# Handling of the short last edge group in the gather, window-sum and node-part steps of all three edge passes

A Trainium2 kernel in raw Bass, reviewed for correctness before it was run.

## The reference

~~~python
import numpy as np
import jax
import jax.numpy as jnp
def _softmax(x, axis=-1):
    return jax.nn.softmax(x, axis=axis)
def _gelu(x):
    return jax.nn.gelu(x, approximate=True)
def _silu(x):
    return jax.nn.silu(x)
def _sigmoid(x):
    return jax.nn.sigmoid(x)
def _layernorm(x, axis=-1, eps=1e-05):
    m = jnp.mean(x, axis=axis, keepdims=True)
    v = jnp.var(x, axis=axis, keepdims=True)
    return (x - m) / jnp.sqrt(v + eps)
def _scatter_add(tgt, idx, src, axis=0):
    return tgt.at[idx].add(src)
def _segment_sum(src, seg, n):
    return jax.ops.segment_sum(src, seg, n)
kernel_name = 'mk_gnn_resnorm_d2_gnn_r8_b28215'
def setup_inputs(seed: int=0):
    np.random.seed(seed)
    _w = jnp.asarray
    def _rec_inputs():
        import jax
        import jax.numpy as jnp
        _gk = jax.random.key(seed)
        x = -0.0001006 + 1 * jax.random.normal(jax.random.fold_in(_gk, 1), (6250, 96), jnp.float32)
        _s = jax.random.randint(jax.random.fold_in(_gk, 2), (100000,), 0, 6250, jnp.int32)
        _d = jax.random.randint(jax.random.fold_in(_gk, 3), (100000,), 0, 6250, jnp.int32)
        _loop = jnp.arange(6250, dtype=jnp.int32)
        src = jnp.concatenate([_s, _d, _loop])
        dst = jnp.concatenate([_d, _s, _loop])
        _o = jnp.argsort(dst, stable=True)
        src = src[_o]
        dst = dst[_o]
        edge_attr_32 = 0.000196303 + 1.00016 * jax.random.normal(jax.random.fold_in(_gk, 12), (206250, 32), jnp.float32)
        return (x, src, dst, edge_attr_32)
    x, src, dst, edge_attr_32 = _rec_inputs()
    def _L0_gnn_setup():
        import jax, jax.numpy as jnp
        import numpy as np
        N_NODES = 6250
        N_EDGES = 100000
        D_FEAT = 96
        L = 0.5
        key = jax.random.key(seed)
        k1, k2, k3 = jax.random.split(key, 3)
        h = jax.random.normal(k1, (N_NODES, D_FEAT), dtype=jnp.float32)
        src = jax.random.randint(k2, (N_EDGES,), 0, N_NODES, dtype=jnp.int64)
        dst = jax.random.randint(k3, (N_EDGES,), 0, N_NODES, dtype=jnp.int64)
        return {'h': h, 'src': src, 'dst': dst}
    _L0_gnn_all = _L0_gnn_setup()
    _L0_gnn_in = {k: v for k, v in _L0_gnn_all.items() if k in ()}
    del _L0_gnn_all
    def _L1_gnn_setup():
        import jax, jax.numpy as jnp
        import numpy as np
        N, E = (6250, 100000)
        ND, ED = (96, 32)
        def _gelu(x):
            return jax.nn.gelu(x, approximate=False)
        key = jax.random.key(seed)
        ks = jax.random.split(key, 16)
        s = lambda fan_in: 1.0 / np.sqrt(fan_in)
        inp = {'x': jax.random.normal(ks[0], (N, ND), jnp.float32), 'edge_index': jax.random.randint(ks[1], (2, E), 0, N, jnp.int32), 'edge_attr': jax.random.normal(ks[2], (E, ED), jnp.float32), 'mW1': jax.random.uniform(ks[3], (ND + ED, ND), jnp.float32, -s(ND + ED), s(ND + ED)), 'mb1': jnp.zeros((ND,), jnp.float32), 'mW2': jax.random.uniform(ks[4], (ND, ND), jnp.float32, -s(ND), s(ND)), 'mb2': jnp.zeros((ND,), jnp.float32), 'gW1': jax.random.uniform(ks[5], (ND + ED, ND), jnp.float32, -s(ND + ED), s(ND + ED)), 'gb1': jnp.zeros((ND,), jnp.float32), 'gW2': jax.random.uniform(ks[6], (ND, 1), jnp.float32, -s(ND), s(ND)), 'gb2': jnp.zeros((1,), jnp.float32), 'uW1': jax.random.uniform(ks[7], (2 * ND, ND), jnp.float32, -s(2 * ND), s(2 * ND)), 'ub1': jnp.zeros((ND,), jnp.float32), 'uW2': jax.random.uniform(ks[8], (ND, ND), jnp.float32, -s(ND), s(ND)), 'ub2': jnp.zeros((ND,), jnp.float32), 'ln_g': jnp.ones((ND,), jnp.float32), 'ln_b': jnp.zeros((ND,), jnp.float32)}
        return inp
    _L1_gnn_all = _L1_gnn_setup()
    _L1_gnn_in = {k: v for k, v in _L1_gnn_all.items() if k in ('mW1', 'mb1', 'mW2', 'mb2', 'gW1', 'gb1', 'gW2', 'gb2', 'uW1', 'ub1', 'uW2', 'ub2', 'ln_g', 'ln_b')}
    del _L1_gnn_all
    return {'x': x, 'src': src, 'dst': dst, 'edge_attr_32': edge_attr_32, 'L1_gnn_mW1': _L1_gnn_in['mW1'], 'L1_gnn_mb1': _L1_gnn_in['mb1'], 'L1_gnn_mW2': _L1_gnn_in['mW2'], 'L1_gnn_mb2': _L1_gnn_in['mb2'], 'L1_gnn_gW1': _L1_gnn_in['gW1'], 'L1_gnn_gb1': _L1_gnn_in['gb1'], 'L1_gnn_gW2': _L1_gnn_in['gW2'], 'L1_gnn_gb2': _L1_gnn_in['gb2'], 'L1_gnn_uW1': _L1_gnn_in['uW1'], 'L1_gnn_ub1': _L1_gnn_in['ub1'], 'L1_gnn_uW2': _L1_gnn_in['uW2'], 'L1_gnn_ub2': _L1_gnn_in['ub2'], 'L1_gnn_ln_g': _L1_gnn_in['ln_g'], 'L1_gnn_ln_b': _L1_gnn_in['ln_b']}
def reference(x, src, dst, edge_attr_32, L1_gnn_mW1, L1_gnn_mb1, L1_gnn_mW2, L1_gnn_mb2, L1_gnn_gW1, L1_gnn_gb1, L1_gnn_gW2, L1_gnn_gb2, L1_gnn_uW1, L1_gnn_ub1, L1_gnn_uW2, L1_gnn_ub2, L1_gnn_ln_g, L1_gnn_ln_b):
    import jax
    import jax.numpy as jnp
    def _L0_gnn_ref(h, src, dst):
        import jax, jax.numpy as jnp
        import numpy as np
        N_NODES = 6250
        N_EDGES = 100000
        D_FEAT = 96
        L = 0.5
        N = h.shape[0]
        deg = jax.ops.segment_sum(jnp.ones_like(dst, dtype=h.dtype), dst, num_segments=N)
        inv_deg = (1.0 / jnp.maximum(deg, 1.0))[:, None]
        def mean_agg(x):
            msg_sum = jax.ops.segment_sum(x[src], dst, num_segments=N)
            return msg_sum * inv_deg
        neigh1 = mean_agg(h)
        neigh2 = mean_agg(neigh1)
        return L * neigh1 + (1.0 - L) * neigh2
    def _L1_gnn_ref(x, edge_index, edge_attr, mW1, mb1, mW2, mb2, gW1, gb1, gW2, gb2, uW1, ub1, uW2, ub2, ln_g, ln_b):
        import jax, jax.numpy as jnp
        import numpy as np
        N, E = (6250, 100000)
        ND, ED = (96, 32)
        def _gelu(x):
            return jax.nn.gelu(x, approximate=False)
        src, dst = (edge_index[0], edge_index[1])
        edge_input = jnp.concatenate([x[src], edge_attr], axis=-1)
        messages = _gelu(edge_input @ mW1 + mb1) @ mW2 + mb2
        gates = jax.nn.sigmoid(_gelu(edge_input @ gW1 + gb1) @ gW2 + gb2)
        aggregated = jax.ops.segment_sum(messages * gates, dst, num_segments=x.shape[0])
        combined = jnp.concatenate([x, aggregated], axis=-1)
        update = _gelu(combined @ uW1 + ub1) @ uW2 + ub2
        h = x + update
        mu = jnp.mean(h, axis=-1, keepdims=True)
        var = jnp.mean(jnp.square(h - mu), axis=-1, keepdims=True)
        return (h - mu) * jax.lax.rsqrt(var + 1e-05) * ln_g + ln_b
    edge_index = jnp.stack([src, dst])
    x = _layernorm(x + _L0_gnn_ref(x, src, dst), axis=-1)
    x = _layernorm(x + _L1_gnn_ref(x, edge_index, edge_attr_32, L1_gnn_mW1, L1_gnn_mb1, L1_gnn_mW2, L1_gnn_mb2, L1_gnn_gW1, L1_gnn_gb1, L1_gnn_gW2, L1_gnn_gb2, L1_gnn_uW1, L1_gnn_ub1, L1_gnn_uW2, L1_gnn_ub2, L1_gnn_ln_g, L1_gnn_ln_b), axis=-1)
    return x
_drawn_inputs = setup_inputs
def setup_inputs(seed=0):
    import zlib
    import numpy as np
    out = dict(_drawn_inputs(seed))
    spreads = {'L1_gnn_mb1': (0.0, 0.281),
     'L1_gnn_mb2': (0.0, 0.1),
     'L1_gnn_gb1': (0.0, 2.0),
     'L1_gnn_ub1': (0.0, 0.424),
     'L1_gnn_ub2': (0.0, 0.1),
     'L1_gnn_ln_g': (1.0, 0.2),
     'L1_gnn_ln_b': (0.0, 0.1)}
    factors = {'L1_gnn_gW1': 8.0, 'L1_gnn_gW2': 8.0}
    for name, (base, spread) in spreads.items():
        noise = np.random.default_rng([zlib.crc32(name.encode()), seed]).standard_normal(out[name].shape)
        drawn = base * np.exp(spread * noise) if base else spread * noise
        out[name] = jnp.asarray(drawn.astype(out[name].dtype))
    for name, factor in factors.items():
        out[name] = (out[name] * factor).astype(out[name].dtype)
    return out
~~~

## The kernel before

This version passed the check below.

~~~python
from contextlib import ExitStack
import concourse.bass as bass
from concourse import mybir
ALU = mybir.AluOpType
ACT = mybir.ActivationFunctionType
F32 = mybir.dt.float32
I32 = mybir.dt.int32
U32 = mybir.dt.uint32
AX_X = mybir.AxisListType.X
P = 128
N, E, D, DE = 6250, 206250, 96, 32
NT = -(-N // P)
NP = NT * P
GT = 8
GE = GT * P
NG = -(-E // GE)
RING = 4
ROUNDS = NG // RING
W = 64
NW = -(-(N + 1) // W)
AW = NP + W
DA = D + 1
D2 = 2 * D
C = 7
NC = NT // C
CN = C * P
HALF = GT // 2
EPS = 1e-5
assert NC * C == NT and (NG * GE - E) < GE and NW * W <= AW
def bass_gnn(nc, x, src, dst, ea, w_node, w_edge, w_msg2, w_gate2, b_gate2, w_upd1x, w_upd1a, b_upd1,
             w_upd2, ln_gb, out):
    neigh_table = nc.dram_tensor("neigh_table", [NP, D], F32, kind="Internal").ap()
    hidden_table = nc.dram_tensor("hidden_table", [NP, D2], F32, kind="Internal").ap()
    x_table = x.rearrange("p (t f) -> (p t) f", f=D)
    with ExitStack() as ctx:
        def sb(name, shape, dt=F32):
            return ctx.enter_context(nc.sbuf_tensor(name, shape, dt))
        def sem(name):
            return ctx.enter_context(nc.semaphore(name))
        ident = sb("ident", [P, P])
        iota_i = sb("iota_i", [P, W], I32)
        iota = sb("iota", [P, W])
        ones = sb("ones", [P, P])
        w_node_sb = sb("w_node_sb", [DA, D2])
        w_edge_sb = sb("w_edge_sb", [P, HALF, D2])
        w_msg2_sb = sb("w_msg2_sb", [DA, D])
        w_gate2_sb = sb("w_gate2_sb", [P, D])
        b_gate2_sb = sb("b_gate2_sb", [P, 1])
        half_b_gate2 = sb("half_b_gate2", [P, 1])
        w_upd1x_sb = sb("w_upd1x_sb", [D, D])
        w_upd1a_sb = sb("w_upd1a_sb", [D, D])
        b_upd1_sb = sb("b_upd1_sb", [D, 1])
        w_upd2_sb = sb("w_upd2_sb", [DA, D])
        ln_gb_sb = sb("ln_gb_sb", [P, 2 * D])
        local = sb("local", [P, NG, GT])
        ext = sb("ext", [P, 2, NG])
        ext_red = sb("ext_red", [P, 4])
        spread = sb("spread", [P, NG])
        wide = sb("wide", [P, NG])
        first = sb("first", [P, NG])
        n_win = sb("n_win", [P, NG])
        first_i = sb("first_i", [1, NG], I32)
        n_win_i = sb("n_win_i", [1, NG], I32)
        idx = sb("idx", [P, RING, GT], I32)
        rows = sb("rows", [P, RING, GT, DA])
        hid = sb("hid", [P, RING, GT, D2 + 1])
        ea_sb = sb("ea_sb", [P, RING, 2 * P])
        here = sb("here", [P, GT])
        hot = sb("hot", [P, GT, W])
        hot01 = sb("hot01", [P, GT, W])
        prod = sb("prod", [P, GT, D])
        ext_diag = prod[:, :, :].rearrange("p t f -> p (t f)")[:, 0:4 * P].rearrange("p (q n) -> p q n", q=4)
        gate_dot = sb("gate_dot", [P, GT])
        gate_tanh = sb("gate_tanh", [P, GT])
        gate = sb("gate", [P, GT])
        acc_a = sb("acc_a", [DA, AW])
        acc_b = sb("acc_b", [DA, AW])
        x_nm = sb("x_nm", [P, NT, D])
        neigh_nm = sb("neigh_nm", [P, NT, D])
        dst_i = neigh_nm[:, :, :].rearrange("p t f -> p (t f)")[:, 0:NG * GT].bitcast(I32)
        inv_deg = sb("inv_deg", [P, NT])
        xT = sb("xT", [D, NC, CN])
        stage = sb("stage", [DA, C, P])
        stage_x = sb("stage_x", [DA, C, P])
        aggT = sb("aggT", [D, CN])
        updT = sb("updT", [DA, CN])
        t0 = sb("t0", [P, C, D])
        t1 = sb("t1", [P, C, D])
        t2 = sb("t2", [P, C, D])
        col = sb("col", [P, 8, C])
        minus_half = sb("minus_half", [P, C])
        hid_nm = sb("hid_nm", [P, C, D2])
        out_nm = neigh_nm
        psum = ctx.enter_context(nc.psum_tensor("psum", [P, 8, 512], F32))
        win_ps = psum[0:DA, 0, 0:W]
        pre_ps = [psum[:, 1 + 2 * h:3 + 2 * h, :].rearrange("p b (t n) -> p (b t) n", t=2)[:, :, 0:D2]
                  for h in range(2)]
        slots = psum[:, :, :].rearrange("p b (s n) -> p (b s) n", n=P)
        turned = slots[:, 0:C, :]
        turned_x = slots[:, 8:8 + C, :]
        hid_ps = psum[:, 4:8, :].rearrange("p b (t n) -> p (b t) n", t=2)[:, 0:C, 0:D2]
        s_weights = sem("s_weights")
        s_dst = sem("s_dst")
        s_x = sem("s_x")
        s_pool_const = sem("s_pool_const")
        s_pro = sem("s_pro")
        s_ext_turned = sem("s_ext_turned")
        s_ext_spread = sem("s_ext_spread")
        s_meta = sem("s_meta")
        s_ones = sem("s_ones")
        s_half_bias = sem("s_half_bias")
        s_half = sem("s_half")
        class EdgePass:
            def __init__(self, name):
                self.idx_loaded = [sem(f"{name}_idx_loaded{k}") for k in range(RING)]
                self.gathered = [sem(f"{name}_gathered{k}") for k in range(RING)]
                self.row_free = [sem(f"{name}_row_free{k}") for k in range(RING)]
                self.matched = sem(f"{name}_matched")
                self.hot_set = sem(f"{name}_hot_set")
                self.window_summed = sem(f"{name}_window_summed")
                self.window_added = sem(f"{name}_window_added")
                self.here_set = sem(f"{name}_here_set")
                self.here_moved = sem(f"{name}_here_moved")
                self.more_matched = sem(f"{name}_more_matched")
                self.more_hot_set = sem(f"{name}_more_hot_set")
                self.more_summed = sem(f"{name}_more_summed")
                self.more_added = sem(f"{name}_more_added")
                self.done = sem(f"{name}_done")
        pass1, pass2, pass3 = EdgePass("p1"), EdgePass("p2"), EdgePass("p3")
        ea_loaded = [sem(f"ea_loaded{k}") for k in range(RING)]
        pre_summed = sem("pre_summed")
        pre_added = sem("pre_added")
        hidden_done = sem("hidden_done")
        gate_prod = sem("gate_prod")
        gate_dotted = sem("gate_dotted")
        gate_tanhed = sem("gate_tanhed")
        gate_set = sem("gate_set")
        class NodePhase:
            def __init__(self, name):
                self.staged = sem(f"{name}_staged")
                self.turned = sem(f"{name}_turned")
                self.step = sem(f"{name}_step")
                self.read = sem(f"{name}_read")
                self.var = [sem(f"{name}_var{q}") for q in range(2)]
                self.rstd = [sem(f"{name}_rstd{q}") for q in range(2)]
                self.normed = sem(f"{name}_normed")
                self.affine = sem(f"{name}_affine")
                self.x_kept = sem(f"{name}_x_kept")
                self.x_turned = sem(f"{name}_x_turned")
                self.x_staged = sem(f"{name}_x_staged")
                self.product = sem(f"{name}_product")
                self.copied = sem(f"{name}_copied")
                self.hidden = sem(f"{name}_hidden")
                self.out_done = sem(f"{name}_out_done")
                self.stored = sem(f"{name}_stored")
        node1, node2, node3 = NodePhase("n1"), NodePhase("n2"), NodePhase("n3")
        block = ctx.enter_context(nc.Block())
        def steps(eng, sem_, base):
            n = [0]
            def step(ins):
                n[0] += 1
                ins.then_inc(sem_, 1)
                eng.wait_ge(sem_, base + n[0])
            return step, n
        def over_groups(eng, body, last=NG):
            with eng.Fori(0, last // RING) as i:
                for k in range(RING):
                    body(i * RING + k, k, i)
            for g in range(last // RING * RING, last):
                body(g, g % RING, g // RING)
        @block.sync
        def _(sp):
            def load_idx(ps, g, k):
                sp.dma_start(idx[:, k, :], src[bass.ds(g, 1), :, :].rearrange("g p t -> (g p) t")).then_inc(
                    ps.idx_loaded[k], 16)
            def load_ea(g, k):
                sp.dma_start(ea_sb[:, k, :], ea[bass.ds(g, 1), :, :].rearrange("g p n -> (g p) n")).then_inc(
                    ea_loaded[k], 16)
            for k in range(RING):
                load_idx(pass1, k, k)
            sp.dma_start(dst_i, dst).then_inc(s_dst, 16)
            for to, of in ((w_node_sb[:, :], w_node), (w_edge_sb[:, :, :].rearrange("p t n -> p (t n)"), w_edge), (w_msg2_sb[:, :], w_msg2), (w_gate2_sb[:, :], w_gate2),
                           (b_gate2_sb[:, :], b_gate2), (w_upd1x_sb[:, :], w_upd1x), (w_upd1a_sb[:, :], w_upd1a),
                           (b_upd1_sb[:, :], b_upd1), (w_upd2_sb[:, :], w_upd2), (ln_gb_sb[:, :], ln_gb)):
                sp.dma_start(to, of).then_inc(s_weights, 16)
            sp.dma_start(x_nm[:, :, :].rearrange("p t f -> p (t f)"), x).then_inc(s_x, 16)
            def feed(ps):
                def refill(g, k, i):
                    sp.wait_ge(ps.gathered[k], 16 * GT * (i + 1))
                    load_idx(ps, g + RING, k)
                over_groups(sp, refill, NG - RING)
            def store_table(node, table, of, f):
                view = table.rearrange("(p t) f -> p (t f)", p=P)
                with sp.Fori(0, NC) as c:
                    sp.wait_ge(node.copied, c + 2)
                    sp.dma_start(view[:, bass.ds(c * (C * f), C * f)], of(c)).then_inc(node.stored, 16)
            feed(pass1)
            for k in range(RING):
                sp.wait_ge(pass1.gathered[k], 16 * GT * len(range(k, NG, RING)))
                load_idx(pass2, k, k)
            flat = neigh_nm[:, :, :].rearrange("p t f -> p (t f)")
            store_table(node1, neigh_table, lambda c: flat[:, bass.ds(c * (C * D), C * D)], D)
            feed(pass2)
            for k in range(RING):
                sp.wait_ge(pass2.gathered[k], 16 * GT * len(range(k, NG, RING)))
                load_idx(pass3, k, k)
                load_ea(k, k)
            with sp.Fori(0, NC) as c:
                sp.wait_ge(node2.copied, c + 2)
                sp.dma_start(hidden_table.rearrange("(p t) f -> p (t f)", p=P)[:, bass.ds(c * (C * D2), C * D2)],
                             hid_nm[:, :, :].rearrange("p t f -> p (t f)")).then_inc(node2.stored, 16)
            def refill3(g, k, i):
                sp.wait_ge(pass3.gathered[k], 16 * GT * (i + 1))
                load_idx(pass3, g + RING, k)
                sp.wait_ge(pre_summed, 2 * g + 2)
                load_ea(g + RING, k)
            over_groups(sp, refill3, NG - RING)
            with sp.Fori(0, NC) as c:
                sp.wait_ge(node3.out_done, c + 1)
                sp.dma_start(out[:, bass.ds(c * (C * D), C * D)],
                             out_nm[:, :, :].rearrange("p t f -> p (t f)")[:, bass.ds(c * (C * D), C * D)]).then_inc(
                    node3.stored, 16)
            sp.wait_ge(node3.stored, 16 * NC)
        @block.gpsimd
        def _(pool):
            nc.gpsimd.memset(ident[:], 0.0).then_inc(s_pool_const, 1)
            nc.gpsimd.iota(iota_i[:], pattern=[[1, W]], base=0, channel_multiplier=0).then_inc(s_pool_const, 1)
            pool.wait_ge(s_pool_const, 2)
            nc.gpsimd.affine_select(out=ident[:], in_=ident[:], compare_op=ALU.not_equal, fill=1.0, base=0,
                                    pattern=[[-1, P]], channel_multiplier=1).then_inc(s_pool_const, 1)
            def gather_all(ps, table, buf, width):
                def gather(g, k, i):
                    pool.wait_ge(ps.idx_loaded[k], 16 * (i + 1))
                    pool.wait_ge(ps.row_free[k], i + 1)
                    pool.nop(nofuse=True)
                    for t in range(GT):
                        pool.indirect_dma_start(
                            buf[:, k, t, 0:width], None, table,
                            bass.IndirectOffsetOnAxis(ap=idx[:, k, t:t + 1].bitcast(U32), axis=0),
                        ).then_inc(ps.gathered[k], 16)
                over_groups(pool, gather)
            gather_all(pass1, x_table, rows, D)
            pool.wait_ge(node1.stored, 16 * NC)
            gather_all(pass2, neigh_table, rows, D)
            def rstd(node, q, c):
                pool.wait_ge(node.var[q], c + 1)
                nc.gpsimd.tensor_tensor(col[:, 4 * q + 3, :], col[:, 4 * q + 2, :], minus_half[:, :], ALU.pow)\
                    .then_inc(node.rstd[q], 1)
            with pool.Fori(0, NC) as c:
                rstd(node2, 0, c)
            pool.wait_ge(node2.stored, 16 * (NC + 1))
            gather_all(pass3, hidden_table, hid, D2)
            def affine(c):
                part = out_nm[:, bass.ds(c * C, C), :]
                gain, shift = (ln_gb_sb[:, q * D:q * D + D].unsqueeze(1).to_broadcast([P, C, D]) for q in range(2))
                x_part = x_nm[:, bass.ds(c * C, C), :]
                pool.wait_ge(node3.normed, c + 1)
                for n, (other, op) in enumerate(((gain, ALU.mult), (shift, ALU.add), (x_part, ALU.add))):
                    if n:
                        pool.wait_ge(node3.affine, 3 * c + n)
                    pool.nop(nofuse=True)
                    nc.gpsimd.tensor_tensor(part, part, other, op).then_inc(node3.affine, 1)
            rstd(node3, 0, 0)
            affine(0)
            with pool.Fori(0, NC - 1) as c:
                rstd(node3, 0, c + 1)
                rstd(node3, 1, c)
                affine(c + 1)
            rstd(node3, 1, NC - 1)
        @block.tensor
        def _(pe):
            more = pe.alloc_register("pe_more_windows")
            def sum_windows(ps, g, k, i, rhs_rows):
                n = pe.value_load(n_win_i[0:1, bass.ds(g, 1)], min_val=1, max_val=NW)
                pe.wait_ge(ps.gathered[k], 16 * GT * (i + 1))
                if ps is pass3:
                    pe.wait_ge(hidden_done, 2 * g + 2)
                pe.wait_ge(ps.hot_set, g + 1)
                for t in range(GT):
                    mm = nc.tensor.matmul(win_ps, rhs_rows(k, t), hot[:, t, :], start=(t == 0), stop=(t == GT - 1))
                mm.then_inc(ps.window_summed, 1)
                with pe.If(n > 1):
                    with pe.Fori(1, n):
                        pe.wait_ge(ps.more_hot_set, pe.snap(more, min_val=0, max_val=NG * NW) + 1)
                        for t in range(GT):
                            mm = nc.tensor.matmul(win_ps, rhs_rows(k, t), hot[:, t, :], start=(t == 0),
                                                  stop=(t == GT - 1))
                        mm.then_inc(ps.more_summed, 1)
                        pe.reg_add(more, more, 1)
            pe.wait_ge(s_pool_const, 3)
            pe.wait_ge(s_pro, 2)
            halves = [(0, P), (P, NG)]
            for q in range(4):
                a, b = halves[q % 2]
                mm = nc.tensor.transpose(psum[0:b - a, 1 + q, 0:P], ext[:, q // 2, a:b], ident[:, :])
            mm.then_inc(s_ext_turned, 1)
            pe.wait_ge(s_pro, 4)
            for q in range(4):
                a, b = halves[q % 2]
                mm = nc.tensor.matmul(psum[:, 5 + q // 2, a:b], ones[0:b - a, :], ext_diag[0:b - a, q, 0:b - a],
                                      start=True, stop=True)
            mm.then_inc(s_ext_spread, 1)
            pe.wait_ge(s_meta, 1)
            pe.reg_mov(more, 0)
            over_groups(pe, lambda g, k, i: sum_windows(pass1, g, k, i, lambda k, t: rows[:, k, t, :]))
            with pe.Fori(0, NC) as c:
                pe.wait_ge(node1.staged, c + 1)
                pe.wait_ge(node1.copied, c + 1)
                for j in range(C):
                    mm = nc.tensor.transpose(turned[:, j, 0:DA], stage[:, j, :], ident[0:DA, 0:DA])
                mm.then_inc(node1.turned, 1)
            pe.wait_ge(node1.copied, NC + 1)
            pe.reg_mov(more, 0)
            over_groups(pe, lambda g, k, i: sum_windows(pass2, g, k, i, lambda k, t: rows[:, k, t, :]))
            pe.wait_ge(s_weights, 160)
            def turn_sums(c):
                pe.wait_ge(node2.staged, c + 1)
                pe.wait_ge(node2.read, c + 1)
                for j in range(C):
                    mm = nc.tensor.transpose(turned[:, j, 0:DA], stage[:, j, :], ident[0:DA, 0:DA])
                mm.then_inc(node2.turned, 1)
            def hidden_chunk(c):
                pe.wait_ge(node2.normed, c + 1)
                pe.wait_ge(node2.x_kept, c + 1)
                for j in range(C):
                    mm = nc.tensor.transpose(turned_x[0:D, j, :], t2[:, j, :], ident[:, :])
                mm.then_inc(node2.x_turned, 1)
                pe.wait_ge(node2.x_staged, c + 1)
                pe.wait_ge(node2.copied, c + 1)
                for j in range(C):
                    mm = nc.tensor.matmul(hid_ps[:, j, :], stage_x[:, j, :], w_node_sb[:, :], start=True, stop=True)
                mm.then_inc(node2.product, 1)
            turn_sums(0)
            with pe.Fori(0, NC - 1) as c:
                turn_sums(c + 1)
                hidden_chunk(c)
            hidden_chunk(NC - 1)
            def edge_part(g, k, i, free):
                pe.wait_ge(ea_loaded[k], 16 * (i + 1))
                for h in range(2):
                    if free:
                        pe.wait_ge(pre_added, 2 * g + h - 1)
                    for t in range(HALF):
                        mm = nc.tensor.matmul(pre_ps[h][:, t, :],
                                              ea_sb[:, k, h * P:h * P + P], w_edge_sb[:, t, :], start=True, stop=True)
                    mm.then_inc(pre_summed, 1)
            pe.wait_ge(node2.copied, NC + 1)
            pe.reg_mov(more, 0)
            edge_part(0, 0, 0, False)
            edge_part(1, 1, 0, True)
            def edge_group(g, k, i):
                if not (isinstance(g, int) and g >= NG - 2):
                    edge_part(g + 2, (k + 2) % RING, i + (k + 2) // RING, True)
                sum_windows(pass3, g, k, i, lambda k, t: hid[:, k, t, D:D2 + 1])
            over_groups(pe, edge_group)
            flat_stage = stage[:, :, :].rearrange("f c n -> f (c n)")
            flat_xT = xT[:, :, :].rearrange("f c n -> f (c n)")
            with pe.Fori(0, NC) as c:
                pe.wait_ge(node3.staged, c + 1)
                for q in range(2):
                    mm = nc.tensor.matmul(psum[0:D, q, 0:CN // 2], w_msg2_sb[:, :],
                                          flat_stage[:, q * (CN // 2):(q + 1) * (CN // 2)], start=True, stop=True)
                mm.then_inc(node3.turned, 1)
                pe.wait_ge(node3.x_staged, c + 1)
                for q in range(2):
                    nc.tensor.matmul(psum[0:D, 2 + q, 0:CN // 2], w_upd1x_sb[:, :],
                                     flat_xT[:, bass.ds(c * CN + q * (CN // 2), CN // 2)], start=True, stop=False)
                    mm = nc.tensor.matmul(psum[0:D, 2 + q, 0:CN // 2], w_upd1a_sb[:, :],
                                          aggT[:, q * (CN // 2):(q + 1) * (CN // 2)], start=False, stop=True)
                mm.then_inc(node3.x_turned, 1)
                pe.wait_ge(node3.hidden, c + 1)
                pe.wait_ge(node3.copied, c + 1)
                for j in range(C):
                    mm = nc.tensor.matmul(slots[:, 16 + j, 0:D], updT[:, j * P:(j + 1) * P], w_upd2_sb[:, :],
                                          start=True, stop=True)
                mm.then_inc(node3.product, 1)
        @block.scalar
        def _(act):
            def stage_acc(acc, c):
                view = acc[:, 0:NP].rearrange("f (p t) -> f t p", t=NT)
                return nc.scalar.copy(stage[:, :, :], view[:, bass.ds(c * C, C), :])
            act.wait_ge(pass1.done, 1)
            with act.Fori(0, NC) as c:
                act.wait_ge(node1.turned, c + 1)
                stage_acc(acc_a, c).then_inc(node1.staged, 1)
            act.wait_ge(pass2.done, 1)
            act.wait_ge(node1.turned, NC + 1)
            def copy_hidden(c):
                act.wait_ge(node2.x_turned, c + 2)
                nc.scalar.copy(stage_x[0:D, :, :], turned_x[0:D, :, :]).then_inc(node2.x_staged, 1)
                nc.scalar.copy(xT[:, bass.ds(c, 1), :].rearrange("f a n -> f (a n)"),
                               psum[0:D, 2:4, :].rearrange("p b n -> p (b n)")[:, 0:CN]).then_inc(node2.x_kept, 1)
                act.wait_ge(node2.product, c + 1)
                act.wait_ge(node2.stored, 16 * c + 16)
                nc.scalar.copy(hid_nm[:, :, :], hid_ps).then_inc(node2.copied, 1)
            def stage_sums(c):
                act.wait_ge(node2.turned, c + 1)
                stage_acc(acc_b, c).then_inc(node2.staged, 1)
            stage_sums(0)
            with act.Fori(0, NC - 1) as c:
                stage_sums(c + 1)
                copy_hidden(c)
            copy_hidden(NC - 1)
            def gelu(g, k):
                for h in range(2):
                    act.wait_ge(pre_added, 2 * g + h + 1)
                    part = hid[:, k, HALF * h:HALF * h + HALF, 0:D2]
                    nc.scalar.activation(part, part, ACT.Gelu).then_inc(hidden_done, 1)
            def tanh(g):
                act.wait_ge(gate_dotted, g + 1)
                nc.scalar.activation(gate_tanh[:, :], gate_dot[:, :], ACT.Tanh, bias=half_b_gate2[:, 0:1],
                                     scale=0.5).then_inc(gate_tanhed, 1)
            act.wait_ge(s_half_bias, 1)
            gelu(0, 0)
            gelu(1, 1)
            tanh(0)
            def group(g, k, i):
                last = g if isinstance(g, int) else 0
                if last < NG - 2:
                    gelu(g + 2, (k + 2) % RING)
                if last < NG - 1:
                    tanh(g + 1)
            over_groups(act, group)
            act.wait_ge(pass3.done, 1)
            with act.Fori(0, NC) as c:
                act.wait_ge(node3.turned, c + 1)
                stage_acc(acc_a, c).then_inc(node3.staged, 1)
                act.wait_ge(node3.turned, c + 2)
                nc.scalar.copy(aggT[:, :].rearrange("f (q n) -> f q n", q=2),
                               psum[0:D, 0:2, 0:CN // 2]).then_inc(node3.x_staged, 1)
                act.wait_ge(node3.x_turned, c + 1)
                act.wait_ge(node3.product, c + 1)
                nc.scalar.activation(updT[0:D, :].rearrange("f (q n) -> f q n", q=2), psum[0:D, 2:4, 0:CN // 2],
                                     ACT.Gelu, bias=b_upd1_sb[:, 0:1]).then_inc(node3.hidden, 1)
        @block.vector
        def _(dve):
            nc.vector.memset(minus_half[:, :], -0.5)
            for one in (ones[:, :], rows[:, :, :, D:DA], hid[:, :, :, D2:D2 + 1], stage_x[D:DA, :, :], updT[D:DA, :]):
                last = nc.vector.memset(one, 1.0)
            last.then_inc(s_ones, 1)
            dve.wait_ge(s_ones, 1)
            for ps in (pass1, pass2, pass3):
                for free in (*ps.row_free, ps.window_added, ps.more_added):
                    dve.sem_inc(free, 1)
            for free in (node1.turned, node1.copied, node2.turned, node2.read, node2.x_turned, node2.x_kept, node2.copied,
                         node3.turned, node3.product, node3.copied):
                dve.sem_inc(free, 1)
            dve.sem_inc(node2.stored, 16)
            step, n = steps(dve, s_pro, 0)
            dve.wait_ge(s_dst, 16)
            step(nc.vector.tensor_copy(local[:, :, :].rearrange("p g t -> p (g t)"), dst_i))
            nc.vector.tensor_reduce(ext[:, 0, :], local[:, :, :], AX_X, ALU.max)
            step(nc.vector.tensor_reduce(ext[:, 1, :], local[:, :, :], AX_X, ALU.min, negate=True))
            dve.wait_ge(s_ext_turned, 1)
            parts = [P, NG - P, P, NG - P]
            for q in range(4):
                last = nc.vector.tensor_reduce(ext_red[0:parts[q], q:q + 1], psum[0:parts[q], 1 + q, 0:P], AX_X,
                                               ALU.max)
            step(last)
            for q in range(4):
                last = nc.vector.tensor_scalar(ext_diag[0:parts[q], q, 0:parts[q]], ident[0:parts[q], 0:parts[q]],
                                               ext_red[0:parts[q], q:q + 1], None, ALU.mult)
            step(last)
            dve.wait_ge(s_ext_spread, 1)
            largest, neg_least = psum[:, 5, 0:NG], psum[:, 6, 0:NG]
            step(nc.vector.tensor_copy(first[:, :], neg_least))
            step(nc.vector.tensor_tensor(spread[:, :], largest, first[:, :], ALU.add))
            step(nc.vector.tensor_scalar(wide[:, :], spread[:, :], float(W), None, ALU.is_ge))
            step(nc.vector.tensor_scalar(n_win[:, :], wide[:, :], float(NW - 1), 1.0, ALU.mult, ALU.add))
            step(nc.vector.tensor_scalar(wide[:, :], wide[:, :], -1.0, None, ALU.add))
            step(nc.vector.tensor_tensor(first[:, :], first[:, :], wide[:, :], ALU.mult))
            step(nc.vector.tensor_tensor(local[:, :, :], local[:, :, :],
                                         first[:, :].unsqueeze(2).to_broadcast([P, NG, GT]), ALU.subtract))
            nc.vector.tensor_copy(first_i[:, :], first[0:1, :])
            step(nc.vector.tensor_copy(n_win_i[:, :], n_win[0:1, :]))
            dve.sem_inc(s_meta, 1)
            dve.wait_ge(s_pool_const, 3)
            nc.vector.tensor_copy(iota[:, :], iota_i[:, :])
            nc.vector.memset(acc_a[:, :], 0.0)
            step(nc.vector.memset(acc_b[:, :], 0.0))
            more = dve.alloc_register("dve_more_windows")
            wides = dve.alloc_register("dve_wide_groups")
            column = dve.alloc_register("dve_column")
            over_tiles = iota[:, :].unsqueeze(1).to_broadcast([P, GT, W])
            def over_window(a):
                return a.unsqueeze(2).to_broadcast([P, GT, W])
            def match(ps, g):
                to = hot01 if ps is pass3 else hot
                nc.vector.tensor_tensor(to[:, :, :], over_tiles,
                                        over_window(local[:, bass.ds(g, 1), :].rearrange("p g t -> p (g t)")),
                                        ALU.is_equal).then_inc(ps.matched if ps is pass3 else ps.hot_set, 1)
            def add_windows(ps, acc, g, k):
                n = dve.value_load(n_win_i[0:1, bass.ds(g, 1)], min_val=1, max_val=NW)
                base = dve.value_load(first_i[0:1, bass.ds(g, 1)], min_val=0, max_val=N)
                dve.wait_ge(ps.window_summed, g + 1)
                dve.wait_ge(ps.window_added, g + 1)
                cols = acc[:, bass.ds(base, W)]
                nc.vector.tensor_tensor(cols, cols, win_ps, ALU.add).then_inc(ps.window_added, 1)
                with dve.If(n > 1):
                    nc.vector.tensor_scalar(here[:, :], local[:, bass.ds(g, 1), :].rearrange("p g t -> p (g t)"),
                                            0.0, None, ALU.add).then_inc(ps.here_set, 1)
                    dve.reg_mov(column, W)
                    with dve.Fori(1, n):
                        before = dve.snap(more, min_val=0, max_val=NG * NW)
                        dve.wait_ge(ps.here_set, dve.snap(wides, min_val=0, max_val=NG) + 1)
                        dve.wait_ge(ps.more_added, before + 1)
                        nc.vector.tensor_scalar(here[:, :], here[:, :], -float(W), None, ALU.add)\
                            .then_inc(ps.here_moved, 1)
                        dve.wait_ge(ps.here_moved, before + 1)
                        nc.vector.tensor_tensor(hot[:, :, :], over_tiles, over_window(here[:, :]), ALU.is_equal)\
                            .then_inc(ps.more_matched, 1)
                        dve.wait_ge(ps.more_matched, before + 1)
                        factor = over_window(gate[:, :]) if ps is pass3 else hot[:, :, :]
                        nc.vector.tensor_tensor(hot[:, :, :], hot[:, :, :], factor, ALU.mult)\
                            .then_inc(ps.more_hot_set, 1)
                        dve.wait_ge(ps.more_summed, before + 1)
                        dve.wait_ge(ps.window_added, g + 2)
                        cols = acc[:, bass.ds(dve.snap(column, min_val=0, max_val=AW - W), W)]
                        nc.vector.tensor_tensor(cols, cols, win_ps, ALU.add).then_inc(ps.more_added, 1)
                        dve.reg_add(more, more, 1)
                        dve.reg_add(column, column, W)
                    dve.reg_add(wides, wides, 1)
                dve.sem_inc(ps.row_free[k], 1)
            def end_pass(ps):
                dve.wait_ge(ps.window_added, NG + 1)
                dve.wait_ge(ps.more_added, dve.snap(more, min_val=0, max_val=NG * NW) + 1)
                dve.sem_inc(ps.done, 1)
            def mean_pass(ps, acc):
                for register in (more, wides):
                    dve.reg_mov(register, 0)
                match(ps, 0)
                def group(g, k, i):
                    add_windows(ps, acc, g, k)
                    if not (isinstance(g, int) and g == NG - 1):
                        match(ps, g + 1)
                over_groups(dve, group)
                end_pass(ps)
            mean_pass(pass1, acc_a)
            def per_feature(a, f=D):
                return a.unsqueeze(2).to_broadcast([P, C, f])
            K1 = 2
            with dve.Fori(0, NC) as c:
                step, n = steps(dve, node1.step, c * K1)
                inv = inv_deg[:, bass.ds(c * C, C)]
                dve.wait_ge(node1.turned, c + 2)
                step(nc.vector.tensor_scalar(col[:, 0, :], turned[:, :, D], 1.0, None, ALU.max))
                step(nc.vector.reciprocal(inv, col[:, 0, :]))
                nc.vector.tensor_tensor(neigh_nm[:, bass.ds(c * C, C), :], turned[:, :, 0:D], per_feature(inv),
                                        ALU.mult).then_inc(node1.copied, 1)
                assert n[0] == K1
            dve.wait_ge(s_weights, 160)
            nc.vector.tensor_scalar(half_b_gate2[:, :], b_gate2_sb[:, :], 0.5, None, ALU.mult).then_inc(s_half_bias, 1)
            nc.vector.memset(acc_a[:, :], 0.0)
            dve.wait_ge(s_x, 16)
            dve.wait_ge(node1.copied, NC + 1)
            nc.vector.scalar_tensor_tensor(out=x_nm[:, :, :], in0=neigh_nm[:, :, :], scalar=0.5, in1=x_nm[:, :, :],
                                           op0=ALU.mult, op1=ALU.add).then_inc(s_half, 1)
            nc.vector.tensor_scalar(inv_deg[:, :], inv_deg[:, :], 0.5, None, ALU.mult).then_inc(s_half, 1)
            mean_pass(pass2, acc_b)
            dve.wait_ge(s_half, 2)
            def norm(node, q, c, step, src_ap, out_ap, scratch, last_inc):
                mean, var, den, rstd = (col[:, 4 * q + m, :] for m in range(4))
                step(nc.vector.tensor_reduce(mean, src_ap, AX_X, ALU.add))
                step(nc.vector.tensor_scalar(mean, mean, 1.0 / D, None, ALU.mult))
                step(nc.vector.tensor_tensor(out_ap, src_ap, per_feature(mean), ALU.subtract))
                step(nc.vector.tensor_tensor(scratch, out_ap, out_ap, ALU.mult))
                step(nc.vector.tensor_reduce(var, scratch, AX_X, ALU.add))
                nc.vector.tensor_scalar(den, var, 1.0 / D, EPS, ALU.mult, ALU.add).then_inc(node.var[q], 1)
                dve.wait_ge(node.rstd[q], c + 1)
                nc.vector.tensor_tensor(out_ap, out_ap, per_feature(rstd), ALU.mult).then_inc(last_inc, 1)
            K2 = 7
            with dve.Fori(0, NC) as c:
                step, n = steps(dve, node2.step, c * K2)
                tiles = bass.ds(c * C, C)
                dve.wait_ge(node2.turned, c + 2)
                nc.vector.tensor_tensor(t1[:, :, :], turned[:, :, 0:D], per_feature(inv_deg[:, tiles]), ALU.mult)\
                    .then_inc(node2.read, 1)
                dve.wait_ge(node2.read, c + 2)
                step(nc.vector.tensor_tensor(t0[:, :, :], t1[:, :, :], x_nm[:, tiles, :], ALU.add))
                dve.wait_ge(node2.x_turned, c + 1)
                norm(node2, 0, c, step, t0[:, :, :], t2[:, :, :], t1[:, :, :], node2.normed)
                dve.wait_ge(node2.normed, c + 1)
                step(nc.vector.tensor_scalar(x_nm[:, tiles, :], t2[:, :, :], 0.0, None, ALU.add))
                assert n[0] == K2, n
            for register in (more, wides):
                dve.reg_mov(register, 0)
            def add_node_part(g, k, i):
                dve.wait_ge(pass3.gathered[k], 16 * GT * (i + 1))
                for h in range(2):
                    dve.wait_ge(pre_summed, 2 * g + h + 1)
                    part = hid[:, k, HALF * h:HALF * h + HALF, 0:D2]
                    nc.vector.tensor_tensor(part, part, pre_ps[h], ALU.add).then_inc(pre_added, 1)
            def gate_products(g, k):
                dve.wait_ge(hidden_done, 2 * g + 2)
                nc.vector.tensor_tensor(prod[:, :, :], hid[:, k, :, 0:D],
                                        w_gate2_sb[:, :].unsqueeze(1).to_broadcast([P, GT, D]), ALU.mult)\
                    .then_inc(gate_prod, 1)
                dve.wait_ge(gate_prod, g + 1)
                nc.vector.tensor_reduce(gate_dot[:, :], prod[:, :, :], AX_X, ALU.add).then_inc(gate_dotted, 1)
                match(pass3, g)
            def weigh(g):
                dve.wait_ge(gate_tanhed, g + 1)
                nc.vector.tensor_scalar(gate[:, :], gate_tanh[:, :], 0.5, 0.5, ALU.mult, ALU.add).then_inc(gate_set, 1)
                dve.wait_ge(pass3.matched, g + 1)
                dve.wait_ge(gate_set, g + 1)
                nc.vector.tensor_tensor(hot[:, :, :], hot01[:, :, :], over_window(gate[:, :]), ALU.mult)\
                    .then_inc(pass3.hot_set, 1)
            add_node_part(0, 0, 0)
            add_node_part(1, 1, 0)
            gate_products(0, 0)
            weigh(0)
            def group(g, k, i):
                last = g if isinstance(g, int) else 0
                if last < NG - 2:
                    add_node_part(g + 2, (k + 2) % RING, i + (k + 2) // RING)
                if last < NG - 1:
                    gate_products(g + 1, (k + 1) % RING)
                add_windows(pass3, acc_a, g, k)
                if last < NG - 1:
                    weigh(g + 1)
            over_groups(dve, group)
            end_pass(pass3)
            K3 = 5
            def first_norm(c, before):
                step, n = steps(dve, node3.step, before)
                tiles = bass.ds(c * C, C)
                dve.wait_ge(node3.product, c + 2)
                nc.vector.tensor_tensor(t0[:, :, :], slots[:, 16:16 + C, 0:D], x_nm[:, tiles, :], ALU.add)\
                    .then_inc(node3.copied, 1)
                dve.wait_ge(node3.copied, c + 2)
                norm(node3, 0, c, step, t0[:, :, :], out_nm[:, tiles, :], t1[:, :, :], node3.normed)
                assert n[0] == K3, n
            def second_norm(c, before):
                step, n = steps(dve, node3.step, before)
                tiles = bass.ds(c * C, C)
                dve.wait_ge(node3.affine, 3 * c + 3)
                norm(node3, 1, c, step, out_nm[:, tiles, :], out_nm[:, tiles, :], t1[:, :, :], node3.out_done)
            dve.wait_ge(node2.step, NC * K2)
            first_norm(0, 0)
            with dve.Fori(0, NC - 1) as c:
                first_norm(c + 1, (2 * c + 1) * K3)
                second_norm(c, (2 * c + 2) * K3)
            second_norm(NC - 1, (2 * NC - 1) * K3)
def kernel(x, src, dst, edge_attr_32, L1_gnn_mW1, L1_gnn_mb1, L1_gnn_mW2, L1_gnn_mb2, L1_gnn_gW1, L1_gnn_gb1,
           L1_gnn_gW2, L1_gnn_gb2, L1_gnn_uW1, L1_gnn_ub1, L1_gnn_uW2, L1_gnn_ub2, L1_gnn_ln_g, L1_gnn_ln_b):
    import numpy as np
    import concourse.bacc as bacc
    from concourse.bass_utils import run_bass_kernel_spmd
    (x, src, dst, ea, mW1, mb1, mW2, mb2, gW1, gb1, gW2, gb2, uW1, ub1, uW2, ub2, ln_g, ln_b) = (
        np.asarray(a) for a in (
            x, src, dst, edge_attr_32, L1_gnn_mW1, L1_gnn_mb1, L1_gnn_mW2, L1_gnn_mb2, L1_gnn_gW1, L1_gnn_gb1,
            L1_gnn_gW2, L1_gnn_gb2, L1_gnn_uW1, L1_gnn_ub1, L1_gnn_uW2, L1_gnn_ub2, L1_gnn_ln_g, L1_gnn_ln_b))
    pad = NG * GE - E
    def rows_of(*parts):
        return np.concatenate([p.reshape(-1, p.shape[-1]) for p in parts], axis=0)
    src_l = np.concatenate([src, np.zeros(pad, src.dtype)]).reshape(NG, GT, P)
    dst_l = np.concatenate([dst, np.full(pad, N, dst.dtype)]).reshape(NG, GT, P)
    ea_l = np.concatenate([ea, np.zeros((pad, DE), ea.dtype)]).reshape(NG, 2, HALF, P, DE)
    node_w = np.concatenate([rows_of(gW1[:D], gb1), rows_of(mW1[:D], mb1)], axis=1)
    edge_w = np.concatenate([gW1[D:], mW1[D:]], axis=1)
    edge_w_apart = np.zeros((HALF, DE, HALF, D2), edge_w.dtype)
    for t in range(HALF):
        edge_w_apart[t, :, t] = edge_w
    ins = {
        "x": np.concatenate([x, np.zeros((NP - N, D), x.dtype)]).reshape(P, NT * D),
        "src": src_l.transpose(0, 2, 1),
        "dst": dst_l.transpose(2, 0, 1).reshape(P, NG * GT),
        "ea": ea_l.transpose(0, 2, 4, 1, 3).reshape(NG, P, 2 * P),
        "w_node": node_w,
        "w_edge": edge_w_apart.reshape(P, HALF * D2),
        "w_msg2": rows_of(mW2, mb2),
        "w_gate2": np.tile(gW2.reshape(1, D), (P, 1)),
        "b_gate2": np.tile(gb2.reshape(1, 1), (P, 1)),
        "w_upd1x": uW1[:D],
        "w_upd1a": uW1[D:],
        "b_upd1": ub1.reshape(D, 1),
        "w_upd2": rows_of(uW2, ub2),
        "ln_gb": np.tile(np.concatenate([ln_g, ln_b]).reshape(1, 2 * D), (P, 1)),
    }
    nc = bacc.Bacc("TRN2", target_bir_lowering=False, num_devices=1)
    arrays, args = {}, []
    for name, a in ins.items():
        a = np.ascontiguousarray(a)
        arrays[f"in_{name}"] = a
        args.append(nc.dram_tensor(f"in_{name}", a.shape, mybir.dt.from_np(a.dtype), kind="ExternalInput").ap())
    args.append(nc.dram_tensor("out_nodes", (P, NT * D), F32, kind="ExternalOutput").ap())
    bass_gnn(nc, *args)
    r = run_bass_kernel_spmd(nc, [arrays], core_ids=[0])
    return r.results[0]["out_nodes"].reshape(NP, D)[:N]
~~~

## The change

The edge list fills 201 groups of eight 128-edge tiles and leaves 426 edges, which need only four tiles in group 202. The change gathers and sums only those `LT` tiles in the last group, so no indirect DMA or window-sum matmul is spent on tiles made entirely of padding. The waits on the `gathered` semaphores follow through `gathered_by`. The third pass's vector loop peels its last turn so that the look-ahead to the last group sees a Python integer and waits for the smaller count.

~~~diff
--- before.py
+++ after.py
@@ -24,8 +24,9 @@
 C = 7
 NC = NT // C
 CN = C * P
 HALF = GT // 2
+LT = -(-(E - (NG - 1) * GE) // P)
 EPS = 1e-5
 assert NC * C == NT and (NG * GE - E) < GE and NW * W <= AW
 def bass_gnn(nc, x, src, dst, ea, w_node, w_edge, w_msg2, w_gate2, b_gate2, w_upd1x, w_upd1a, b_upd1,
              w_upd2, ln_gb, out):
@@ -161,13 +162,20 @@
                 n[0] += 1
                 ins.then_inc(sem_, 1)
                 eng.wait_ge(sem_, base + n[0])
             return step, n
-        def over_groups(eng, body, last=NG):
-            with eng.Fori(0, last // RING) as i:
+        def tiles_of(g):
+            return LT if isinstance(g, int) and g == NG - 1 else GT
+        def gathered_by(g, i):
+            return 16 * (GT * i + tiles_of(g))
+        def last_turn(k):
+            return range(k, NG, RING)[-1], len(range(k, NG, RING)) - 1
+        def over_groups(eng, body, last=NG, peeled=0):
+            turns = last // RING - peeled
+            with eng.Fori(0, turns) as i:
                 for k in range(RING):
                     body(i * RING + k, k, i)
-            for g in range(last // RING * RING, last):
+            for g in range(turns * RING, last):
                 body(g, g % RING, g // RING)
         @block.sync
         def _(sp):
             def load_idx(ps, g, k):
@@ -195,15 +203,15 @@
                     sp.wait_ge(node.copied, c + 2)
                     sp.dma_start(view[:, bass.ds(c * (C * f), C * f)], of(c)).then_inc(node.stored, 16)
             feed(pass1)
             for k in range(RING):
-                sp.wait_ge(pass1.gathered[k], 16 * GT * len(range(k, NG, RING)))
+                sp.wait_ge(pass1.gathered[k], gathered_by(*last_turn(k)))
                 load_idx(pass2, k, k)
             flat = neigh_nm[:, :, :].rearrange("p t f -> p (t f)")
             store_table(node1, neigh_table, lambda c: flat[:, bass.ds(c * (C * D), C * D)], D)
             feed(pass2)
             for k in range(RING):
-                sp.wait_ge(pass2.gathered[k], 16 * GT * len(range(k, NG, RING)))
+                sp.wait_ge(pass2.gathered[k], gathered_by(*last_turn(k)))
                 load_idx(pass3, k, k)
                 load_ea(k, k)
             with sp.Fori(0, NC) as c:
                 sp.wait_ge(node2.copied, c + 2)
@@ -232,9 +240,9 @@
                 def gather(g, k, i):
                     pool.wait_ge(ps.idx_loaded[k], 16 * (i + 1))
                     pool.wait_ge(ps.row_free[k], i + 1)
                     pool.nop(nofuse=True)
-                    for t in range(GT):
+                    for t in range(tiles_of(g)):
                         pool.indirect_dma_start(
                             buf[:, k, t, 0:width], None, table,
                             bass.IndirectOffsetOnAxis(ap=idx[:, k, t:t + 1].bitcast(U32), axis=0),
                         ).then_inc(ps.gathered[k], 16)
@@ -271,21 +279,22 @@
         def _(pe):
             more = pe.alloc_register("pe_more_windows")
             def sum_windows(ps, g, k, i, rhs_rows):
                 n = pe.value_load(n_win_i[0:1, bass.ds(g, 1)], min_val=1, max_val=NW)
-                pe.wait_ge(ps.gathered[k], 16 * GT * (i + 1))
+                pe.wait_ge(ps.gathered[k], gathered_by(g, i))
                 if ps is pass3:
                     pe.wait_ge(hidden_done, 2 * g + 2)
                 pe.wait_ge(ps.hot_set, g + 1)
-                for t in range(GT):
-                    mm = nc.tensor.matmul(win_ps, rhs_rows(k, t), hot[:, t, :], start=(t == 0), stop=(t == GT - 1))
+                for t in range(tiles_of(g)):
+                    mm = nc.tensor.matmul(win_ps, rhs_rows(k, t), hot[:, t, :], start=(t == 0),
+                                          stop=(t == tiles_of(g) - 1))
                 mm.then_inc(ps.window_summed, 1)
                 with pe.If(n > 1):
                     with pe.Fori(1, n):
                         pe.wait_ge(ps.more_hot_set, pe.snap(more, min_val=0, max_val=NG * NW) + 1)
-                        for t in range(GT):
+                        for t in range(tiles_of(g)):
                             mm = nc.tensor.matmul(win_ps, rhs_rows(k, t), hot[:, t, :], start=(t == 0),
-                                                  stop=(t == GT - 1))
+                                                  stop=(t == tiles_of(g) - 1))
                         mm.then_inc(ps.more_summed, 1)
                         pe.reg_add(more, more, 1)
             pe.wait_ge(s_pool_const, 3)
             pe.wait_ge(s_pro, 2)
@@ -584,9 +593,9 @@
                 assert n[0] == K2, n
             for register in (more, wides):
                 dve.reg_mov(register, 0)
             def add_node_part(g, k, i):
-                dve.wait_ge(pass3.gathered[k], 16 * GT * (i + 1))
+                dve.wait_ge(pass3.gathered[k], gathered_by(g, i))
                 for h in range(2):
                     dve.wait_ge(pre_summed, 2 * g + h + 1)
                     part = hid[:, k, HALF * h:HALF * h + HALF, 0:D2]
                     nc.vector.tensor_tensor(part, part, pre_ps[h], ALU.add).then_inc(pre_added, 1)
@@ -617,9 +626,9 @@
                     gate_products(g + 1, (k + 1) % RING)
                 add_windows(pass3, acc_a, g, k)
                 if last < NG - 1:
                     weigh(g + 1)
-            over_groups(dve, group)
+            over_groups(dve, group, peeled=1)
             end_pass(pass3)
             K3 = 5
             def first_norm(c, before):
                 step, n = steps(dve, node3.step, before)
~~~

## The check

The check is the build for the chip, then a run in the instruction-level simulator with its race detector on. The run must end, and the outputs must be finite and agree with the reference within bounds. The ways it can end:

A. it passes
B. a data race: two accesses to the same memory (SBUF, PSUM or DRAM) that nothing orders, a PSUM bank conflict among them
C. a semaphore race: a wait that different increments can meet, or an increment or clear that is not ordered with a wait and can change what the wait sees
D. deadlock or hang: instructions wait on each other for ever, whether the build finds the cycle, the simulator stops, or the run times out
E. NaN or inf turns up in an output or on the way
F. wrong values: finite, but they differ from the reference by more than the check allows
G. a read of memory that was never written or still holds another tile's data, or an access out of bounds
H. the build refuses the kernel: no space, an operand or instruction that the hardware rules do not allow, or a check of the builder such as low-precision accumulation
I. the chip stops the program with an error

## The review, before the run

Constants: `NG` = ceil(206250/1024) = 202. The last group holds 206250 − 201·1024 = 426 edges, so `LT` = 4. Group 201 has k = 1 and i = 50.

**Gather counts against waits (highest risk).** Ring slot 1 gets 50 full groups and then four DMAs, so `gathered[1]` ends at 16·404.
- `gathered_by(201, 50)` gives 16·(400+4), the same number.
- `last_turn` gives (200, 50), (201, 50), (198, 49) and (199, 49), so the sync engine waits for 16·408, 16·404, 16·400 and 16·400. Each is its slot's total.
- `refill` and `refill3` stop at g = 197 and wait for at most 16·8·50. Only full groups stand before that count, so their unchanged formula holds.

**Symbolic against integer g.** `tiles_of` shortens only an `int`.
- Pool gathers and PE `sum_windows` use g itself. Their loops cover 0..199, and 200 and 201 come as integers.
- DVE in pass 3 looks ahead with `add_node_part(g + 2, ...)`. In an unpeeled loop g = 199 would be symbolic, and its wait for 16·408 would never be met.
- `over_groups(dve, group, peeled=1)` ends the loop at g = 195, whose look-ahead is 197. The tail 196..201 is integer, and g = 199 calls `add_node_part(201, 1, 50)`, which waits for 16·404. Group 198 calls `(200, 0, 50)`, which waits for 16·408.
- PE `edge_part(g + 2, ...)` and ACT `gelu(g + 2, ...)` also look ahead from unpeeled loops. They wait on `ea_loaded` and `pre_added`, whose counts do not depend on the tile count.

**Stale tiles 4..7 of slot 1 (least trusted place).** In pass 3, `add_node_part(201)` with h = 1 now updates `hid[:, 1, 4:8]` as group 197 left it.
- Initialised: group 197 gathered and activated it.
- Ordering against PE's reads: `add_windows(197)` waits `window_summed` ≥ 198 on DVE before group 199's look-ahead. A wide group also waits `more_summed`.
- Ordering against ACT's write: `gate_products(197)` waited for `hidden_done`. DVE's own read was covered by `gate_prod`.
- Values: the edge attributes of those tiles are zero padding, so `pre_ps[1]` is zero, and a second Gelu of finite data is finite.
- Use: gates and one-hot columns are formed for all eight tiles, but PE sums only t = 0..3, so nothing stale reaches `win_ps`.

**Reuse across passes.** `rows[:, 1, 4:8]` keeps group 197's data at the end of passes 1 and 2 and is not read for group 201. Pass 2 gathers begin after `node1.stored`, pass 3 after `node2.stored`, as before.

**No new cycle.** Gather 201 needs `row_free[1]` ≥ 51, which is the primed 1 plus 50 groups through 197. DVE gives that increment in group 197 and waits for the gather only in group 199. Slot 1's next DMAs cannot start before the earlier waiters pass, so no count is met by the wrong increment.

**PSUM accumulation.** `start` is at t = 0 and `stop` at `tiles_of(g) - 1` = 3. The increment sits on that last matmul. The PSUM notes in the Trainium skill need the clearing matmul first in each group, and that is kept.

**Numerics and layout.** The 426 edges lie in tiles 0..3 (512 places). The dropped tiles held only edges to dummy node 6250, which `[:N]` removes. The group's window range still includes that node, but about 13 nodes plus it stay far below 64 columns, so the group is not wide.

**Build.** The nested affine waits have the form `2 * g + 2` already uses with `g = i * RING + k`. The peeling adds four more unrolled copies of `add_windows`, with their register loads and `If` blocks. Integer groups already went through the same code, so register pressure is the only small doubt.

Chances: A 93%, B 2%, C 1%, D 1.5%, E 0.5%, F 0.5%, G 0.5%, H 0.9%, I 0.1%.
Forecast: A

## The result

The version passed the check.

## An earlier try

An earlier version of this change deadlocked:

~~~text
DeadlockException: Deadlock detected!
simulate(): machine quiescent with 39 timeline(s) still parked — deadlock:
  core 0 I-1918: parked on DeviceAcquire { device: Engine { engine: PE, component: WAIT_STAGE }, role: OTHER, parts: DeviceParts { mask: 65535, mode: 0 } }
  core 0 I-1918: parked on SemWait { wait: SyncWait { sync_type: semaphore, id: 170, ant_name: Some("p3_hot_set"), wait_mode: sem_ge_imm, wait_value: Some(201), wait_reg: None }, receive_overhead_ns: 29 }
  core 0 I-1919: parked on DeviceAcquire { device: Engine { engine: PE, component: WAIT_STAGE }, role: OTHER, parts: DeviceParts { mask: 65535, mode: 0 } }
  core 0 I-1920: parked on DeviceAcquire { device: Engine { engine: PE, component: WAIT_STAGE }, role: OTHER, parts: DeviceParts { mask: 65535, mode: 0 } }
  core 0 I-1921: parked on DeviceAcquire { device: Engine { engine: PE, component: WAIT_STAGE }, role: OTHER, parts: DeviceParts { mask: 65535, mode: 0 } }
  core 0 I-1922: parked on DeviceAcquire { device: Engine { engine: PE, component: WAIT_STAGE }, role: OTHER, parts: DeviceParts { mask: 65535, mode: 0 } }
[cut]
~~~

From that version to this one:

~~~diff
--- before.py
+++ after.py
@@ -169,11 +169,12 @@
             return 16 * (GT * i + tiles_of(g))
         def last_turn(k):
             return range(k, NG, RING)[-1], len(range(k, NG, RING)) - 1
-        def over_groups(eng, body, last=NG):
-            with eng.Fori(0, last // RING) as i:
+        def over_groups(eng, body, last=NG, peeled=0):
+            turns = last // RING - peeled
+            with eng.Fori(0, turns) as i:
                 for k in range(RING):
                     body(i * RING + k, k, i)
-            for g in range(last // RING * RING, last):
+            for g in range(turns * RING, last):
                 body(g, g % RING, g // RING)
         @block.sync
         def _(sp):
@@ -626,7 +627,7 @@
                 add_windows(pass3, acc_a, g, k)
                 if last < NG - 1:
                     weigh(g + 1)
-            over_groups(dve, group)
+            over_groups(dve, group, peeled=1)
             end_pass(pass3)
             K3 = 5
             def first_norm(c, before):
~~~

## Which parts matter

Each of these was run through the same check:

- the change without its part at lines 205 to 236 (from `sp.wait_ge(pass2.gathered[k], 16 * GT * len(range(k, NG, RING)))`) of the kernel before: failed with a semaphore race ("SemaphoreRace: SP (I-120) waits for semaphore $116 p1_gathered1 >= 6464, which can be met by Pool (I-494) (incremented it to 6416), Pool (I-497) (incremented it to 6432), Pool (I-500) (incremented it to 6448), Pool (I-503) (incremented it to 6464) and also by Pool (I-506) (incremented it to 6480), Pool (I-509) (incremented it to 6496), Pool (I-512) (incremented it to 6512), Pool (I-515) (incremented it to 6528): on hardware the wait may pass after either.")
- the change without its part at lines 279 to 287 (from `for t in range(GT):`) of the kernel before: passed the check

## Why

The change holds because each wait on a `gathered` semaphore asks for a count that Pool really reaches, at the end of a whole group.

**Counts in ring slot 1.** `NG` is 202, and the last group, 201, has k = 1 and i = 50. Fifty full groups give 16·8·50 = 6400. With `for t in range(tiles_of(g)):` group 201 adds 16·4, so the slot ends at 6464. `gathered_by(201, 50)` gives that number to PE, to the vector engine and, through `last_turn`, to the sync engine.

One run shows that the sync wait must not shrink without the gather. With the gather loop and the pass-2 sync wait left as before, the gather issues eight DMAs and the slot runs to 6528. The new pass-1 wait then asks for 6464, in the middle of the group. The tool reported that the wait "can be met by" the increments to 6416 through 6464 "and also by" those to 6480 through 6528. Eight transfers in flight share one semaphore, so the middle count does not say which have landed.

**The vector engine's look-ahead.** `tiles_of` shortens only when `isinstance(g, int)`. In the third pass `group` calls `add_node_part(g + 2, ...)`. Unpeeled, the loop covers groups 0 to 199, and in the trip for 199 the look-ahead to 201 is symbolic, so its wait asks for 16·8·51 = 6528. Nothing increments the slot past 6464.

The earlier try decides this. In vector code order the trip for 199 holds `add_node_part` for 201, then `gate_products` for 200, `add_windows` for 199 and `weigh` for 200. In PE order, the sums of 199 come before those of 200, which wait on `p3_hot_set` >= 201. Only `weigh` of 200 gives the 201st increment, and it stands behind the unmet vector wait. The message shows PE parked at exactly that value. The vector engine's own line is cut, so its position follows from the arithmetic.

With `peeled=1` the loop ends at 195, whose look-ahead is 197. Groups 196 to 201 are integers, so 199 asks for 6464. The peeling is all that differs between the deadlock and the pass.

**Stale tiles 4 to 7.** Slot 1 still holds group 197's data there. The data was gathered, so it is finite. In the third pass the vector engine rewrites it only in group 199's trip, after `add_windows` of 197 waited on `window_summed` and so after PE had read it.

The run with PE summing all eight tiles in the last group also passed, so the shortened matmul range is not needed to keep the numbers right. With finite stale data, the padded destinations keep them right without it: `np.full(pad, N, dst.dtype)` sends those tiles to node 6250, and `[:N]` drops it. No real source index names that row. The shorter range saves matmuls.

**Not settled.** Leaving out the new counts in `sum_windows` or `add_node_part` alone was not run, nor was the pass-2 sync wait by itself. The ordering of the stale tiles rests on reading the code and on the clean run of the race detector. That the last group is narrow is an estimate of about 13 nodes; a wide last group was not run.

## On a chip

No chip run is shown, so the pass leaves real DMA timing and speed open. The waits end on whole-group totals, which is what the Trainium skill's page "DMA: Bandwidth & Descriptors" asks for, since an intermediate semaphore value does not tell which bytes have landed; beyond that nothing shown speaks for the chip.

## The review in hindsight

The forecast was right, and the deciding step was the one on symbolic against integer g: "In an unpeeled loop g = 199 would be symbolic, and its wait for 16·408 would never be met." The earlier try failed in just that way, and the review then closed the matter with numbers: loop to 195, look-ahead to 197, `add_node_part(201, 1, 50)` waiting for 16·404. Its table of slot totals for the sync engine agrees with the race report from the run with the gather left long.

One reason was left unused. The review called the stale tiles the least trusted place and closed it with "PE sums only t = 0..3, so nothing stale reaches `win_ps`". That is true of the code and settles the point for this version, but it is not the only protection, since the run that summed all eight tiles passed as well. The review had the second reason, destination 6250 and `[:N]`, under numerics and applied it only to the dropped edges. The place that the runs show to be fragile is the `gathered` count.

## What to carry to other kernels

When the last trip of a loop issues fewer DMAs, recompute the slot's final count and compare every wait on it, on every engine. A wait above the total hangs, and a wait that falls between two successive group totals can be met in the middle of the later group.

Where a special case is chosen by a Python integer test, look for look-ahead calls such as `g + 2` from a symbolic loop, and peel until every look-ahead to the special trip whose count or range depends on that test gets an integer.
